# Second batch's layer-norm statistics shared between the Vector and Scalar engines, with an earlier normaliser and a reordered value-tile matmul loop

A Trainium2 kernel in raw Bass, reviewed for correctness before it was run.

## The reference

~~~python
import numpy as np
import jax
import jax.numpy as jnp
def _softmax(x, axis=-1):
    return jax.nn.softmax(x, axis=axis)
def _gelu(x):
    return jax.nn.gelu(x, approximate=True)
def _silu(x):
    return jax.nn.silu(x)
def _sigmoid(x):
    return jax.nn.sigmoid(x)
def _layernorm(x, axis=-1, eps=1e-5):
    m = jnp.mean(x, axis=axis, keepdims=True)
    v = jnp.var(x, axis=axis, keepdims=True)
    return (x - m) / jnp.sqrt(v + eps)
def _scatter_add(tgt, idx, src, axis=0):
    return tgt.at[idx].add(src)
def _segment_sum(src, seg, n):
    return jax.ops.segment_sum(src, seg, n)
kernel_name = 'mk_adj_preln_d1_adj_1024_ce7db2'
def setup_inputs(seed: int = 0):
    np.random.seed(seed)
    _w = jnp.asarray
    def _rec_inputs():
        import jax
        import jax.numpy as jnp
        _gk = jax.random.key(seed)
        x = -0.0003929 + 0.9999 * jax.random.normal(jax.random.fold_in(_gk, 1), (32, 512, 1024), jnp.float32)
        _w = (1.0 + jnp.arange(512, dtype=jnp.float32)) ** -0.5
        _w = _w / _w.mean()
        _pij = jnp.clip(0.0078125 * _w[:, None] * _w[None, :], 0.0, 1.0)
        _a = jax.random.uniform(jax.random.fold_in(_gk, 2), (512, 512)) < _pij
        _a = jnp.logical_or(_a, jnp.swapaxes(_a, -1, -2))
        _a = jnp.logical_or(_a, jnp.eye(512, dtype=bool))
        _af = _a.astype(jnp.float32)
        _af = _af * jax.random.uniform(jax.random.fold_in(_gk, 3), (512, 512), jnp.float32, 0.05, 0.198159)
        adj = _af
        return x, adj
    x, adj = _rec_inputs()
    def _L0_gnn_setup():
        import jax, jax.numpy as jnp
        import numpy as np
        NEG_SLOPE = 0.01
        key = jax.random.key(seed)
        k1, k2, k3, k4, k5 = jax.random.split(key, 5)
        B, C, N, O = (32, 512, 1024, 512)
        x = jax.random.normal(k1, (B, C, N), dtype=jnp.float32)
        wq = jax.random.normal(k2, (C,), dtype=jnp.float32) * (1.0 / np.sqrt(C))
        wk = jax.random.normal(k3, (C,), dtype=jnp.float32) * (1.0 / np.sqrt(C))
        wm = jax.random.normal(k4, (O, C), dtype=jnp.float32) * (1.0 / np.sqrt(C))
        bm = jax.random.normal(k5, (O,), dtype=jnp.float32) * 0.01
        return {'x': x, 'wq': wq, 'wk': wk, 'wm': wm, 'bm': bm}
    _L0_gnn_all = _L0_gnn_setup()
    _L0_gnn_in = {k: v for k, v in _L0_gnn_all.items() if k in ('wq', 'wk', 'bm', )}
    del _L0_gnn_all
    return {
        "x": x,
        "adj": adj,
        "L0_gnn_wq": _L0_gnn_in["wq"],
        "L0_gnn_wk": _L0_gnn_in["wk"],
        "L0_gnn_bm": _L0_gnn_in["bm"],
    }
def reference(x, adj, L0_gnn_wq, L0_gnn_wk, L0_gnn_bm):
    import jax
    import jax.numpy as jnp
    def _L0_gnn_ref(x, wq, wk, wm, bm):
        import jax, jax.numpy as jnp
        import numpy as np
        NEG_SLOPE = 0.01
        q = jnp.einsum('c,bcn->bn', wq, x)
        k = jnp.einsum('c,bcn->bn', wk, x)
        scores = q[:, None, :] + k[:, :, None]
        scores = jnp.where(scores > 0, scores, NEG_SLOPE * scores)
        att = jax.nn.softmax(scores, axis=-1)
        agg = jnp.einsum('bcn,bmn->bcm', x, att)
        out = jnp.einsum('oc,bcm->bom', wm, agg) + bm[None, :, None]
        return jax.nn.relu(out)
    h = jnp.maximum(_layernorm(x, axis=-1), 0.0)
    x = x + _L0_gnn_ref(h, L0_gnn_wq, L0_gnn_wk, adj, L0_gnn_bm)
    return x
_drawn_inputs = setup_inputs
def setup_inputs(seed=0):
    import zlib
    import numpy as np
    out = dict(_drawn_inputs(seed))
    spreads = {}
    factors = {'L0_gnn_wq': 8.0, 'L0_gnn_wk': 8.0, 'L0_gnn_bm': 6.631}
    for name, (base, spread) in spreads.items():
        noise = np.random.default_rng([zlib.crc32(name.encode()), seed]).standard_normal(out[name].shape)
        drawn = base * np.exp(spread * noise) if base else spread * noise
        out[name] = jnp.asarray(drawn.astype(out[name].dtype))
    for name, factor in factors.items():
        out[name] = (out[name] * factor).astype(out[name].dtype)
    return out
~~~

## The kernel before

This version passed the check below.

Parts that the change does not touch are left out, as marked.

~~~python
from contextlib import ExitStack
import concourse.bass as bass
from concourse import mybir
F32 = mybir.dt.float32
F16 = mybir.dt.float16
I32 = mybir.dt.int32
ALU = mybir.AluOpType
ACT = mybir.ActivationFunctionType
AX = mybir.AxisListType
P = 128
H_SCALE = 2.0 ** 10
P_SCALE = 2.0 ** 15
V_BITS = 2.0 ** 9
Q_BITS = 2.0 ** 12
EPS = 1e-5
LEAK = 0.01
NEWTON = 3
RATIO_CAP = 80.0
def gnn_layer(nc, x, adj, wq, wk, bm, out):
    B, C, N = x.shape
    O = adj.shape[0]
    CT, NT, OT = C // P, N // P, O // P
    HALF = N // 2
    U = 2 * OT
    G = 2 * NT
    RING = 3
    OH = O // 2
    QK = 2
    MIX = 4
    assert C == O == 512 and HALF == 512 and B % 2 == 0 and B >= 8
    PAIRS = B // 2 - 1
    with ExitStack() as ctx:
        def sb(name, shape, dt=F32):
            return ctx.enter_context(nc.sbuf_tensor(name, shape, dt))
        def bank(name):
            return ctx.enter_context(nc.psum_tensor(name, [P, 512], F32))
        def sem(name):
            return ctx.enter_context(nc.semaphore(name))
        xs = sb("xs", [P, CT, N])
        h_hi = sb("h_hi", [P, 2, CT, N], F16)
        h_lo = sb("h_lo", [P, 2, CT, N], F16)
        h32 = sb("h32", [P, 2, N])
        v_hi = sb("v_hi", [P, 2, NT, O], F16)
        v_lo = sb("v_lo", [P, 2, NT, O], F16)
        p_hi = sb("p_hi", [P, 2, NT, HALF], F16)
        p_lo = sb("p_lo", [P, 2, NT, HALF], F16)
        ab_row = sb("ab_row", [P, 2, N])
        den_row = sb("den_row", [P, 2, N])
        den_out = sb("den_out", [P, N])
        y = sb("y", [P, 2, HALF])
        res = sb("res", [P, U, HALF])
        wmT_hi = sb("wmT_hi", [P, CT, 2, OH + QK], F16)
        wmT_lo = sb("wmT_lo", [P, CT, 2, OH + QK], F16)
        wm_nat = sb("wm_nat", [P, OT, C])
        ident = sb("ident", [P, P])
        bias_o = sb("bias_o", [P, OT])
        unscale_o = sb("unscale_o", [P, OT])
        unscale_q = sb("unscale_q", [P, 2])
        x_second = res[:, :, :].rearrange("p (c h) n -> p c (h n)", h=2)
        scrap_wm = den_row[:, :, :].rearrange("p r (h c) -> p (r h) c", h=2)
        wqk_pad = sb("wqk_pad", [P, P])
        wqk_col = sb("wqk_col", [P, 2, CT])
        scrap_wqk = sb("scrap_wqk", [P, 2, CT])
        wqk_part = sb("wqk_part", [P, 2])
        ones = sb("ones", [P, P])
        rows = sb("rows", [P, OT + 2])
        pow2 = sb("pow2", [P, OT + 2])
        inv2 = sb("inv2", [P, OT + 2])
        stats = sb("stats", [P, CT, 2, 6])
        moments = sb("moments", [P, CT, 2])
        var_eps = sb("var_eps", [P, CT])
        rstd = sb("rstd", [P, CT])
        half_y2 = sb("half_y2", [P, CT])
        t_y = sb("t_y", [P, CT])
        ln_scale = sb("ln_scale", [P, 2, CT])
        ln_shift = sb("ln_shift", [P, 2, CT])
        qk4 = sb("qk4", [P, NT, QK])
        qk = sb("qk", [P, 2, NT])
        qmax_p = sb("qmax_p", [P, 1])
        qmax = sb("qmax", [P, 1])
        logs = sb("logs", [P, 3, NT])
        cols = sb("cols", [P, 2, 3, NT])
        den_part = sb("den_part", [P, 2, NT])
        den = sb("den", [P, NT])
        ab_pad = sb("ab_pad", [P, P])
        ab_col = ab_pad[:, 0:2 * NT].rearrange("p (r t) -> p r t", r=2)
        ab_t = sb("ab_t", [2 * NT, P])
        den_dram = nc.dram_tensor("den_rows", (2, P, NT), F32, kind="Internal").ap()
        ab_dram = nc.dram_tensor("ab_rows", (2, NT, P), F32, kind="Internal").ap()
        pair = [ctx.enter_context(nc.psum_tensor(f"pair{i}", [P, 2, 512], F32)) for i in range(2)]
        mix = [pair[i // 2][:, i % 2, :] for i in range(MIX)]
        ring = [bank(f"p_ring{i}") for i in range(RING)]
# ... lines 93 to 95 left out
        wqkT_ps = small[:, 256:256 + P]
        sums_ps = small[:, 64:64 + QK]
        qk_ps = small[:, 0:NT * QK].rearrange("p (t i) -> p t i", i=QK)
        qk_lo_ps = small[:, 32:32 + NT * QK].rearrange("p (t i) -> p t i", i=QK)
        ab_ps = small[:, 128:128 + P]
        qmax_ps = small[:, 384:384 + P]
        s_wv = sem("wq_wk_rows_loaded")
        s_wp = sem("wq_wk_pad_zeroed")
        s_wqT = sem("wq_wk_transposed")
        s_wcp = sem("wq_wk_columns_ready")
        s_bl = sem("bias_loaded")
        s_on = sem("ones_ready")
        s_ws = sem("wq_wk_sums")
        s_w = [sem(f"wm_loaded_{i}") for i in range(OT)]
        s_x = [sem(f"x_loaded_{c}") for c in range(CT)]
        s_x1 = [sem(f"x1_loaded_{c}") for c in range(CT)]
        s_xr = [sem(f"x_residual_loaded_{k}") for k in range(U)]
        s_id = sem("identity_ready")
        s_abs = sem("abs_sums")
        s_su = sem("scaling_chain")
        s_wc = sem("wqk_chain")
        s_un = sem("unscales_ready")
        s_wqk = sem("wqk_ready")
        s_wm = [sem(f"wm_scaled_{i}") for i in range(2)]
        s_wt = sem("wmT_transposed")
        s_wh = sem("wmT_hi_ready")
        s_wl = sem("wmT_lo_ready")
        s_ln = sem("ln_chain")
        s_hhi = sem("h_hi_ready")
        s_h32 = sem("h32_ready")
        s_h32f = sem("first_h32_upper_channels")
        s_hlo = sem("h_split")
        s_qk = sem("first_qk_done")
        s_qf = sem("first_qk_copied")
        s_qc = sem("q_chain")
        s_qmT = sem("qmax_spread")
        s_exp = sem("exponentials")
        s_dw = sem("den_rows_written")
        s_dr = sem("den_rows_loaded")
        s_dn = sem("denominator_chain")
        s_aw = sem("ab_rows_written")
        s_ar = [sem(f"ab_rows_loaded_{i}") for i in range(2)]
        s_az = sem("ab_pad_zeroed")
        s_aT = sem("ab_transposed")
        s_at = sem("ab_rows_copied")
        s_lk = sem("leak_ready")
        s_p = sem("weight_ready")
        s_phi = sem("p_hi_ready")
        s_plo = sem("p_lo_ready")
        s_v = sem("v_psum_done")
# ... lines 146 to 151 left out
        def nxt(b, by=1):
            j = b[1] + by
            return (b[0] + j // 2, j % 2)
        def at(b, batch):
            return isinstance(b[0], int) and b == batch
        def cnt(b, per, n):
# ... lines 158 to 162 left out
        LN_OPS = 3 + 3 * NEWTON + 2 + 1
        Q_OPS = 7
        DEN_PARTS = 2
        DEN_LEN = N // DEN_PARTS
        D_OPS = NT * DEN_PARTS + 3
        block = ctx.enter_context(nc.Block())
        @block.sync
        def _(sp):
# ... lines 171 to 195 left out
            def load_ab_rows(b):
                sp.wait_ge(s_aw, cnt(b, 16, 16))
                for hf in range(2):
                    nodes = slice(hf * HALF, (hf + 1) * HALF)
                    sp.dma_start(ab_row[:, :, nodes],
                                 ab_dram.rearrange("r t p -> r (t p)")[:, nodes].partition_broadcast(P)).then_inc(s_ar[hf], 16)
            for c in range(CT):
                sp.dma_start(xs[:, c, :], channels(first, c)).then_inc(s_x[c], 16)
            for ot in range(OT):
                sp.dma_start(wm_nat[:, ot, :], adj[ot * P:(ot + 1) * P, :]).then_inc(s_w[ot], 16)
            for c in range(CT):
                sp.dma_start(x_second[:, c, :], channels(second, c)).then_inc(s_x1[c], 16)
            write_den_rows(first)
            load_den_rows(first)
# ... lines 210 to 245 left out
        def _(pe):
# ... lines 247 to 264 left out
            def first_qk(nt, lower):
                nodes = slice(nt * P, (nt + 1) * P)
                for ct in range(CT):
# ... lines 268 to 270 left out
                    else:
                        pe.matmul(qk_ps[:, nt, :], h_hi[:, 0, ct, nodes], w_hi, start=(ct == 0), stop=False)
                        mm = pe.matmul(qk_ps[:, nt, :], h_hi[:, 0, ct, nodes], w_lo, start=False, stop=(ct == CT - 1))
                return mm
            def first_pass(nt, ct, h, w, start=False, stop=False):
                for half in range(2):
                    mm = pe.matmul(pair[nt % 2][:, half, 0:OH], h[:, 0, ct, nt * P:(nt + 1) * P], w[:, ct, half, 0:OH],
                                   start=start, stop=stop)
                return mm
            def first_tiles():
                for ct in range(CT):
                    pe.wait_ge(s_hhi, ct + 1)
                    pe.wait_ge(s_wh, ct + 1)
                    first_pass(0, ct, h_hi, wmT_hi, start=(ct == 0))
                pe.wait_ge(s_wqk, 2)
                for nt in range(NT):
                    mm = first_qk(nt, False)
                mm.then_inc(s_qk, 1)
                for ct in range(CT):
                    pe.wait_ge(s_wl, ct + 1)
                    first_pass(0, ct, h_hi, wmT_lo)
                for ct in range(CT):
                    first_pass(1, ct, h_hi, wmT_hi, start=(ct == 0))
                pe.wait_ge(s_hlo, CT)
                for nt in range(NT):
                    mm = first_qk(nt, True)
                mm.then_inc(s_qk, 1)
                for ct in range(CT):
                    mm = first_pass(0, ct, h_lo, wmT_hi, stop=(ct == CT - 1))
                mm.then_inc(s_v, 1)
                for ct in range(CT):
                    first_pass(1, ct, h_hi, wmT_lo)
                spread_qmax(first)
                for ct in range(CT):
                    mm = first_pass(1, ct, h_lo, wmT_hi, stop=(ct == CT - 1))
                mm.then_inc(s_v, 1)
            def second_pass(nt, ct, h, w, start=False, stop=False):
                for half, cols_of in enumerate((OH + QK, OH)):
                    mm = pe.matmul(pair[nt % 2][:, half, 0:cols_of], h[:, 1, ct, nt * P:(nt + 1) * P], w[:, ct, half, 0:cols_of],
                                   start=start, stop=stop)
                return mm
            def second_tiles():
                for nt in range(2):
                    pe.wait_ge(s_vlo[nt], NT // 2)
                    for ct in range(CT):
                        pe.wait_ge(s_hhi, CT + ct + 1)
                        second_pass(nt, ct, h_hi, wmT_hi, start=(ct == 0))
                        second_pass(nt, ct, h_hi, wmT_lo)
                for nt in range(2):
                    for ct in range(CT):
                        pe.wait_ge(s_hlo, CT + ct + 1)
                        mm = second_pass(nt, ct, h_lo, wmT_hi, stop=(ct == CT - 1))
                    mm.then_inc(s_v, 1)
            def spread_qmax(b):
                pe.wait_ge(s_qc, cnt(b, Q_OPS, 3))
                pe.transpose(qmax_ps, qmax_p[:, 0:1].to_broadcast([P, P]), ident[:, :]).then_inc(s_qmT, 1)
            def transpose_ab(b):
                if at(b, first):
                    pe.wait_ge(s_az, 1)
                pe.wait_ge(s_dn, cnt(b, D_OPS, D_OPS))
                pe.transpose(ab_ps, ab_pad[:, :], ident[:, :]).then_inc(s_aT, 1)
            def v_tile(b, nt):
                if nt == 0:
                    pe.wait_ge(s_hlo, cnt(b, CT, CT))
                if nt < 2:
                    for i in range(2):
                        wait(pe, s_y[i], cnt(b, U // 2, nt + 3 - U))
                else:
                    pe.wait_ge(s_vlo[nt % 2], cnt(b, NT // 2, nt // 2))
                ps, nodes = pair[nt % 2], slice(nt * P, (nt + 1) * P)
                for half, cols_of in enumerate((OH + QK, OH)):
                    for ct in range(CT):
                        hi, lo = h_hi[:, b[1], ct, nodes], h_lo[:, b[1], ct, nodes]
                        bank, w_hi, w_lo = ps[:, half, 0:cols_of], wmT_hi[:, ct, half, 0:cols_of], wmT_lo[:, ct, half, 0:cols_of]
                        pe.matmul(bank, hi, w_hi, start=(ct == 0), stop=False)
                        pe.matmul(bank, hi, w_lo, start=False, stop=False)
                        mm = pe.matmul(bank, lo, w_hi, start=False, stop=(ct == CT - 1))
                mm.then_inc(s_v, 1)
            def unit(b, k, one, two):
                hf, ot = divmod(k, OT)
                if k >= MIX:
                    pe.wait_ge(s_y[k % 2], cnt(b, U // 2, (k - MIX) // 2 + 1))
                elif one:
                    pe.wait_ge(s_vlo[k // 2], cnt(nxt(b), NT // 2, NT // 2))
                else:
                    pe.wait_ge(s_y[k % 2], cnt(b, U // 2, (k + MIX) // 2 + 1 - U // 2))
                ps, chans = mix[k % MIX], slice(ot * P, (ot + 1) * P)
                for nt in range(NT):
                    if one and (k, nt) == ((MIX + 2, 4) if at(b, first) else (MIX + 1, 5 if two else 3)):
                        transpose_ab(nxt(b))
                    if one and (k, nt) == ((1, 2) if at(b, first) else (0, 3)):
                        spread_qmax(nxt(b))
                    if k == 0 and nt < 2:
                        pe.wait_ge(s_vlo[nt], cnt(b, NT // 2, NT // 2))
                    if ot == 0:
                        pe.wait_ge(s_plo, cnt(b, G, NT * hf + nt + 1))
                    pe.matmul(ps[:, :], v_hi[:, b[1], nt, chans], p_hi[:, hf, nt, :], start=(nt == 0), stop=False)
                    pe.matmul(ps[:, :], v_hi[:, b[1], nt, chans], p_lo[:, hf, nt, :], start=False, stop=False)
                    mm = pe.matmul(ps[:, :], v_lo[:, b[1], nt, chans], p_hi[:, hf, nt, :],
                                   start=False, stop=(nt == NT - 1))
                mm.then_inc(s_acc, 1)
# ... lines 372 to 398 left out
        def _(act):
            def load_weights():
                act.wait_ge(s_wp, 1)
                for i, w in enumerate((wq, wk)):
                    act.dma_start(wqk_pad[i * CT:(i + 1) * CT, :], w.rearrange("(t p) -> t p", p=P)).then_inc(s_wv, 16)
            def load_bias():
                with nc.allow_non_contiguous_dma(reason="512 biases, once"):
                    act.dma_start(bias_o[:, :], bm.rearrange("(t p) -> p t", p=P)).then_inc(s_bl, 16)
            def absolute_sums():
                act.wait_ge(s_wqT, 1)
                act.activation(wqk_col[:, :, :], wqkT_ps[:, 0:2 * CT].rearrange("p (i t) -> p i t", i=2), ACT.Copy).then_inc(s_wcp, 1)
                for i in range(2):
                    act.activation(scrap_wqk[:, i, :], wqkT_ps[:, i * CT:(i + 1) * CT], ACT.Abs,
                                   accum_out=wqk_part[:, i:i + 1]).then_inc(s_abs, 1)
                for ot in range(OT):
                    act.wait_ge(s_w[ot], 16)
                    act.activation(scrap_wm[:, ot, :], wm_nat[:, ot, :], ACT.Abs,
                                   accum_out=rows[:, ot:ot + 1]).then_inc(s_abs, 1)
                load_bias()
            def weights_upper():
                for ct in range(CT):
                    act.wait_ge(s_wt, ct + 1)
                    act.activation(wmT_hi[:, ct, :, 0:OH], wmT_ps[ct].rearrange("p (h o) -> p h o", h=2), ACT.Copy).then_inc(s_wh, 1)
            def h_upper(b, ct):
                if ct == 0:
                    act.wait_ge(s_ln, cnt(b, LN_OPS, LN_OPS))
                    wait(act, s_v, cnt(b, NT, -NT))
                src = x_second if at(b, second) else xs
                act.activation(h_hi[:, b[1], ct, :], src[:, ct, :], ACT.Relu, bias=ln_shift[:, b[1], ct:ct + 1],
                               scale=ln_scale[:, b[1], ct:ct + 1]).then_inc(s_hhi, 1)
            def h_full(b, ct):
                wait(act, s_hlo, cnt(b, CT, ct - 1))
                src = x_second if at(b, second) else xs
                act.activation(h32[:, ct % 2, :], src[:, ct, :], ACT.Relu, bias=ln_shift[:, b[1], ct:ct + 1],
                               scale=ln_scale[:, b[1], ct:ct + 1]).then_inc(s_h32, 1)
            def h_full_first(ct):
                act.activation(ab_row[:, ct - 2, :], xs[:, ct, :], ACT.Relu, bias=ln_shift[:, 0, ct:ct + 1],
                               scale=ln_scale[:, 0, ct:ct + 1]).then_inc(s_h32f, 1)
            def exponentials(b):
                act.wait_ge(s_qc, cnt(b, Q_OPS, Q_OPS))
                act.activation(cols[:, b[1], 0:2, :], logs[:, 0:2, :], ACT.Exp).then_inc(s_exp, 1)
                act.activation(cols[:, b[1], 2, :], logs[:, 2, :], ACT.Exp, scale=1.0 - LEAK).then_inc(s_exp, 1)
            def leak(b, t):
                hf, nt = divmod(t, NT)
                if nt == 0:
                    act.wait_ge(s_ar[hf], cnt(b, 16, 16))
                if t == 0:
                    act.wait_ge(s_exp, cnt(b, 2, 1))
                wait(act, s_plo, cnt(b, G, t - RING + 1 if t >= RING else 0))
                act.activation(ring[t % RING][:, :], ab_row[:, 1, hf * HALF:(hf + 1) * HALF], ACT.Copy,
                               scale=cols[:, b[1], 1, nt:nt + 1]).then_inc(s_lk, 1)
            def p_upper(b, t):
                hf, nt = divmod(t, NT)
                act.wait_ge(s_p, cnt(b, G, t + 1))
                if nt == 0:
                    wait(act, s_acc, cnt(b, U, OT * (hf + 1) - U))
                act.activation(p_hi[:, hf, nt, :], ring[t % RING][:, :], ACT.Copy, scale=P_SCALE).then_inc(s_phi, 1)
            def v_upper(b, nt):
                act.wait_ge(s_v, cnt(b, NT, nt + 1))
                ps = pair[nt % 2]
                if not at(b, first):
                    act.activation(qk4[:, nt, :], ps[:, 0, OH:OH + QK], ACT.Copy)
                act.activation(v_hi[:, b[1], nt, :].rearrange("p (h o) -> p h o", h=2), ps[:, :, 0:OH], ACT.Copy,
                               scale=1.0 / H_SCALE).then_inc(s_vhi, 1)
            def relu(b, k):
                hf, ot = divmod(k, OT)
                if k == 0 and at(b, first):
                    act.wait_ge(s_un, 2)
                    act.wait_ge(s_bl, 16)
                act.wait_ge(s_acc, cnt(b, U, k + 1))
                wait(act, s_add, cnt(b, U, k - 1))
                act.activation(y[:, k % 2, :], mix[k % MIX][:, :], ACT.Relu, bias=bias_o[:, ot:ot + 1],
                               scale=unscale_o[:, ot:ot + 1]).then_inc(s_y[k % 2], 1)
            def period(b, one, two):
                h = nxt(b, 2)
# ... lines 474 to 499 left out
                if one:
                    n = nxt(b)
                    if at(b, first):
                        relu(b, 5)
                        relu(b, 6)
                    leak(n, 0)
                    leak(n, 1)
                    if at(b, first):
                        relu(b, 7)
                    for nt in range(NT):
                        p_upper(n, nt)
                        if nt < NT - 2:
                            leak(n, nt + 2)
                        if nt == 0 and not at(b, first):
                            relu(b, 5)
                        if nt == (1 if two else 3) and not at(b, first):
                            relu(b, 6)
                        if nt == (3 if two else 5) and not at(b, first):
                            relu(b, 7)
                        if two and nt in (4, 6):
                            v_upper(h, nt // 2 - 2)
                else:
                    relu(b, 5)
                    relu(b, 6)
                    relu(b, 7)
                if two:
                    for nt in range(2, NT):
                        v_upper(h, nt)
            load_weights()
            absolute_sums()
            for ct in range(CT):
                h_upper(first, ct)
            weights_upper()
            h_full_first(2)
            h_full_first(3)
            v_upper(first, 0)
            exponentials(first)
            for nt in range(1, 5):
                v_upper(first, nt)
            h_upper(second, 0)
            h_full(second, 0)
            v_upper(first, 5)
            h_upper(second, 1)
            h_full(second, 1)
            v_upper(first, 6)
            h_upper(second, 2)
            v_upper(first, 7)
            h_upper(second, 3)
            h_full(second, 2)
            h_full(second, 3)
            for nt in range(5):
                v_upper(second, nt)
            leak(first, 0)
            leak(first, 1)
            for nt in range(NT):
                p_upper(first, nt)
                if nt in (0, 2, 4):
                    v_upper(second, 5 + nt // 2)
# ... lines 558 to 567 left out
        def _(dve):
            def weight_scales():
                dve.wait_ge(s_abs, OT + 2)
                dve.wait_ge(s_ws, 1)
                dve.tensor_scalar(rows[:, 0:OT], rows[:, 0:OT], 1e-25, 1e30, ALU.max, ALU.min).then_inc(s_su, 1)
                dve.tensor_scalar(rows[:, OT:], sums_ps, 1e-25, 1e30, ALU.max, ALU.min).then_inc(s_su, 1)
                dve.wait_ge(s_su, 2)
                dve.tensor_scalar(pow2[:, :].bitcast(I32), rows[:, :].bitcast(I32), 0x7F800000, None,
                                  ALU.bitwise_and).then_inc(s_su, 1)
                dve.wait_ge(s_su, 3)
                dve.reciprocal(inv2[:, :], pow2[:, :]).then_inc(s_su, 1)
                dve.wait_ge(s_su, 4)
            def weights_lower(ct):
                dve.wait_ge(s_wh, ct + 1)
                dve.tensor_tensor(wmT_lo[:, ct, :, 0:OH], wmT_ps[ct].rearrange("p (h o) -> p h o", h=2),
                                  wmT_hi[:, ct, :, 0:OH], ALU.subtract).then_inc(s_wl, 1)
            def statistics(b, ct):
                if at(b, second):
                    src = x_second
                    dve.wait_ge(s_x1[ct], 16)
                else:
                    src = xs
                    dve.wait_ge(s_x[ct], 16 if at(b, first) else cnt(b, 16, 0))
                for s in range(2):
                    ins = dve.bn_stats(stats[:, ct, s, :], src[:, ct, s * HALF:(s + 1) * HALF])
                if ct == CT - 1:
                    ins.then_inc(s_ln, 1)
            def normaliser(b):
                n = [1]
                def link(ins):
                    ins.then_inc(s_ln, 1)
                    n[0] += 1
                    dve.wait_ge(s_ln, cnt(b, LN_OPS, n[0]))
                dve.wait_ge(s_ln, cnt(b, LN_OPS, 1))
                dve.memset(half_y2[:, :], 0.0)
                for ct in range(CT):
                    ins = dve.bn_aggr(moments[:, ct, :], stats[:, ct, :, :].rearrange("p s j -> p (s j)"))
                link(ins)
                link(dve.tensor_scalar(var_eps[:, :], moments[:, :, 1], EPS, None, ALU.add))
                link(dve.tensor_scalar(rstd[:, :].bitcast(I32), var_eps[:, :].bitcast(I32), -0.5, float(0x5F3759DF),
                                       ALU.mult, ALU.add))
                for _ in range(NEWTON):
                    link(dve.scalar_tensor_tensor(out=half_y2[:, :], in0=rstd[:, :], scalar=-0.5, in1=rstd[:, :],
                                                  op0=ALU.mult, op1=ALU.mult))
                    link(dve.tensor_tensor(t_y[:, :], half_y2[:, :], var_eps[:, :], ALU.mult))
                    link(dve.scalar_tensor_tensor(out=rstd[:, :], in0=t_y[:, :], scalar=1.5, in1=rstd[:, :],
                                                  op0=ALU.add, op1=ALU.mult))
                link(dve.tensor_scalar(ln_scale[:, b[1], :], rstd[:, :], H_SCALE, None, ALU.mult))
                dve.scalar_tensor_tensor(out=ln_shift[:, b[1], :], in0=moments[:, :, 0], scalar=-H_SCALE,
                                         in1=rstd[:, :], op0=ALU.mult, op1=ALU.mult).then_inc(s_ln, 1)
                assert n[0] + 1 == LN_OPS
            def h_full_first(ct):
                dve.wait_ge(s_ln, LN_OPS)
                dve.tensor_scalar(h32[:, ct, :], xs[:, ct, :], ln_scale[:, 0, ct:ct + 1],
                                  ln_shift[:, 0, ct:ct + 1], ALU.mult, ALU.add).then_inc(s_h32, 2)
            def h_lower_first(ct):
                dve.wait_ge(s_hhi, ct + 1)
                if ct < 2:
                    src = h32[:, ct, :]
                    dve.wait_ge(s_h32, 2 * (ct + 1))
                else:
                    src = ab_row[:, ct - 2, :]
                    dve.wait_ge(s_h32f, ct - 1)
                dve.scalar_tensor_tensor(out=h_lo[:, 0, ct, :], in0=src, scalar=0.0,
                                         in1=h_hi[:, 0, ct, :], op0=ALU.max, op1=ALU.subtract).then_inc(s_hlo, 1)
            def copy_ab(b):
                dve.wait_ge(s_aT, cnt(b, 1, 1))
                dve.tensor_copy(ab_t[:, :], ab_ps[0:2 * NT, :]).then_inc(s_at, 1)
            def h_lower(b, ct):
                dve.wait_ge(s_hhi, cnt(b, CT, ct + 1))
                dve.wait_ge(s_h32, cnt(b, CT, ct + 1))
                dve.tensor_tensor(h_lo[:, b[1], ct, :], h32[:, ct % 2, :], h_hi[:, b[1], ct, :],
                                  ALU.subtract).then_inc(s_hlo, 1)
            def q_link(b, n, ins):
                ins.then_inc(s_qc, 1)
                dve.wait_ge(s_qc, cnt(b, Q_OPS, n))
            def q_head(b):
                if at(b, first):
                    dve.wait_ge(s_qk, 2)
                    dve.tensor_copy(qk4[:, :, :], qk_ps).then_inc(s_qf, 1)
# ... lines 648 to 650 left out
                    dve.wait_ge(s_un, 1)
                else:
                    dve.wait_ge(s_vhi, cnt(b, NT, NT))
                q_link(b, 1, dve.tensor_scalar(qk[:, 0, :], qk4[:, :, 0], unscale_q[:, 0:1], None, ALU.mult))
                dve.tensor_scalar(qk[:, 1, :], qk4[:, :, 1], unscale_q[:, 1:2], None, ALU.mult).then_inc(s_qc, 1)
                dve.tensor_reduce(qmax_p[:, :], qk[:, 0, :], AX.X, ALU.max).then_inc(s_qc, 1)
            def q_tail(b):
                dve.wait_ge(s_qmT, cnt(b, 1, 1))
                q_link(b, 4, dve.tensor_reduce(qmax[:, :], qmax_ps, AX.X, ALU.max))
                dve.tensor_scalar(logs[:, 0, :], qk[:, 0, :], qmax[:, 0:1], None, ALU.subtract).then_inc(s_qc, 1)
                dve.tensor_scalar(logs[:, 1, :], qk[:, 0, :], qmax[:, 0:1], LEAK, ALU.subtract,
                                  ALU.mult).then_inc(s_qc, 1)
                dve.tensor_scalar(logs[:, 2, :], qk[:, 1, :], qmax[:, 0:1], RATIO_CAP, ALU.add,
                                  ALU.min).then_inc(s_qc, 1)
            def denominator(b, nt):
# ... lines 666 to 668 left out
                for part in range(DEN_PARTS):
# ... lines 670 to 673 left out
                    dve.scalar_tensor_tensor(out=den_out[:, nodes], in0=den_row[:, 0, nodes],
                                             scalar=cols[:, b[1], 2, nt:nt + 1], in1=den_row[:, 1, nodes],
                                             op0=ALU.mult, op1=ALU.max,
                                             accum_out=den_part[:, part, nt:nt + 1]).then_inc(s_dn, 1)
            def row_scales(b):
                dve.wait_ge(s_dn, cnt(b, D_OPS, NT * DEN_PARTS))
# ... lines 680 to 682 left out
                dve.wait_ge(s_dn, cnt(b, D_OPS, D_OPS - 1))
                dve.tensor_tensor(ab_col[:, 0, :], cols[:, b[1], 2, :], ab_col[:, 1, :], ALU.mult).then_inc(s_dn, 1)
            def weight(b, t):
                hf, nt = divmod(t, NT)
# ... lines 687 to 691 left out
                dve.scalar_tensor_tensor(out=ring[t % RING][:, :], in0=ab_row[:, 0, hf * HALF:(hf + 1) * HALF],
                                         scalar=cols[:, b[1], 0, nt:nt + 1], in1=ring[t % RING][:, :],
                                         op0=ALU.mult, op1=ALU.max).then_inc(s_p, 1)
            def p_lower(b, t):
                hf, nt = divmod(t, NT)
                dve.wait_ge(s_phi, cnt(b, G, t + 1))
                dve.scalar_tensor_tensor(out=p_lo[:, hf, nt, :], in0=ring[t % RING][:, :], scalar=P_SCALE,
                                         in1=p_hi[:, hf, nt, :], op0=ALU.mult, op1=ALU.subtract).then_inc(s_plo, 1)
            def v_lower(b, nt):
                dve.wait_ge(s_vhi, cnt(b, NT, nt + 1))
                dve.scalar_tensor_tensor(out=v_lo[:, b[1], nt, :].rearrange("p (h o) -> p h o", h=2),
                                         in0=pair[nt % 2][:, :, 0:OH], scalar=1.0 / H_SCALE,
                                         in1=v_hi[:, b[1], nt, :].rearrange("p (h o) -> p h o", h=2),
                                         op0=ALU.mult, op1=ALU.subtract).then_inc(s_vlo[nt % 2], 1)
            def half_0(b, two):
                weight(b, 0)
# ... lines 708 to 713 left out
            def early(b, one, two):
                h = nxt(b, 2)
                if one and not at(b, first):
                    q_head(nxt(b))
                weight(b, NT)
# ... lines 719 to 736 left out
            def late(b, one, two, three):
# ... lines 738 to 740 left out
                if two:
                    if three:
                        statistics(nxt(b, 3), 0)
                    for nt in range(2, NT):
                        v_lower(h, nt)
                        if three and 2 <= nt < 1 + CT:
                            statistics(nxt(b, 3), nt - 1)
                        if three and nt == 5:
                            normaliser(nxt(b, 3))
            for ct in range(CT):
                statistics(first, ct)
            normaliser(first)
            weight_scales()
            for ot in range(2):
                dve.tensor_scalar(wm_nat[:, ot, :], wm_nat[:, ot, :], inv2[:, ot:ot + 1], V_BITS,
                                  ALU.mult, ALU.mult).then_inc(s_wm[0], 1)
            h_full_first(0)
            h_full_first(1)
            h_lower_first(0)
            h_lower_first(1)
            for ct in range(CT):
                weights_lower(ct)
            h_lower_first(2)
            h_lower_first(3)
            statistics(second, 0)
            q_head(first)
            v_lower(first, 0)
            q_tail(first)
            v_lower(first, 1)
            statistics(second, 1)
            statistics(second, 2)
            v_lower(first, 2)
            statistics(second, 3)
            v_lower(first, 3)
            normaliser(second)
            v_lower(first, 4)
            denominator(first, 0)
            denominator(first, 1)
            v_lower(first, 5)
            denominator(first, 2)
            denominator(first, 3)
            v_lower(first, 6)
            h_lower(second, 0)
            v_lower(first, 7)
            h_lower(second, 1)
            denominator(first, 4)
            h_lower(second, 2)
            denominator(first, 5)
            h_lower(second, 3)
            denominator(first, 6)
            v_lower(second, 0)
            v_lower(second, 1)
            denominator(first, 7)
            row_scales(first)
            statistics((1, 0), 0)
            copy_ab(first)
            v_lower(second, 2)
            statistics((1, 0), 1)
            statistics((1, 0), 2)
            v_lower(second, 3)
            statistics((1, 0), 3)
            v_lower(second, 4)
            weight(first, 0)
            for nt in range(NT):
# ... lines 805 to 809 left out
                if nt == 4:
                    q_head(second)
            normaliser((1, 0))
            early((0, 0), True, True)
            late((0, 0), True, True, True)
# ... lines 815 to 834 left out
        def _(pool):
# ... lines 836 to 843 left out
            for ot in range(2, OT):
                pool.tensor_scalar(wm_nat[:, ot, :], wm_nat[:, ot, :], inv2[:, ot:ot + 1], V_BITS,
                                   ALU.mult, ALU.mult).then_inc(s_wm[1], 1)
            pool.wait_ge(s_wcp, 1)
            for i in range(2):
                pool.tensor_scalar(wqk_col[:, i, :], wqk_col[:, i, :], inv2[:, OT + i:OT + i + 1], Q_BITS,
                                   ALU.mult, ALU.mult).then_inc(s_wc, 1)
            pool.wait_ge(s_wc, 2)
            hi = wmT_hi[:, :, 0, OH:].rearrange("p t i -> p i t")
            lo = wmT_lo[:, :, 0, OH:].rearrange("p t i -> p i t")
            pool.tensor_copy(hi, wqk_col[:, :, :]).then_inc(s_wqk, 1)
            pool.wait_ge(s_wqk, 1)
            pool.tensor_tensor(lo, wqk_col[:, :, :], hi, ALU.subtract).then_inc(s_wqk, 1)
            pool.tensor_scalar(unscale_q[:, :], pow2[:, OT:OT + 2], 1.0 / (Q_BITS * H_SCALE), None,
                               ALU.mult).then_inc(s_un, 1)
            pool.tensor_scalar(unscale_o[:, :], pow2[:, 0:OT], 1.0 / (V_BITS * P_SCALE), None,
                               ALU.mult).then_inc(s_un, 1)
            def finish(b, k):
                pool.wait_ge(s_xr[k], cnt(b, 16, 16))
# ... lines 863 to 874 left out
_INS = ["x", "adj", "L0_gnn_wq", "L0_gnn_wk", "L0_gnn_bm"]
def kernel(**inputs):
# ... lines 877 to 882 left out
    for name in _INS:
        a = _np.ascontiguousarray(inputs[name])
        arrays[f"in_{name}_dram"] = a
        args.append(nc.dram_tensor(f"in_{name}_dram", a.shape, _mybir.dt.from_np(a.dtype), kind="ExternalInput").ap())
    shape = tuple(inputs["x"].shape)
    args.append(nc.dram_tensor("out_0_dram", shape, _mybir.dt.from_np(_np.dtype("float32")), kind="ExternalOutput").ap())
# ... lines 889 to 892 left out
~~~

## The change

The change shortens the start-up on the Vector engine by moving half of the second batch's layer-norm statistics to the Scalar engine. For channel tiles 2 and 3, a Copy with an accumulator output gives the sum, and a Square biased by the negated mean gives the centred sum of squares. One Vector instruction divides both by N into `moments`, so the second batch's normaliser can run earlier. `v_tile` now walks channel tiles outside and output halves inside, so both halves use the same `h` tile in turn.

~~~diff
--- before.py
+++ after.py
@@ -66,9 +66,12 @@
         rows = sb("rows", [P, OT + 2])
         pow2 = sb("pow2", [P, OT + 2])
         inv2 = sb("inv2", [P, OT + 2])
         stats = sb("stats", [P, CT, 2, 6])
+        p_scrap = p_hi[:, 0, 0:2, :].rearrange("p t n -> p (t n)")
         moments = sb("moments", [P, CT, 2])
+        sums = sb("sums", [P, 2, 2])
+        minus_mean = sb("minus_mean", [P, 2])
         var_eps = sb("var_eps", [P, CT])
         rstd = sb("rstd", [P, CT])
         half_y2 = sb("half_y2", [P, CT])
         t_y = sb("t_y", [P, CT])
@@ -120,8 +123,10 @@
         s_wt = sem("wmT_transposed")
         s_wh = sem("wmT_hi_ready")
         s_wl = sem("wmT_lo_ready")
         s_ln = sem("ln_chain")
+        s_mm = sem("second_means")
+        s_mo = sem("second_moments")
         s_hhi = sem("h_hi_ready")
         s_h32 = sem("h32_ready")
         s_h32f = sem("first_h32_upper_channels")
         s_hlo = sem("h_split")
@@ -337,11 +342,11 @@
                         wait(pe, s_y[i], cnt(b, U // 2, nt + 3 - U))
                 else:
                     pe.wait_ge(s_vlo[nt % 2], cnt(b, NT // 2, nt // 2))
                 ps, nodes = pair[nt % 2], slice(nt * P, (nt + 1) * P)
-                for half, cols_of in enumerate((OH + QK, OH)):
-                    for ct in range(CT):
-                        hi, lo = h_hi[:, b[1], ct, nodes], h_lo[:, b[1], ct, nodes]
+                for ct in range(CT):
+                    hi, lo = h_hi[:, b[1], ct, nodes], h_lo[:, b[1], ct, nodes]
+                    for half, cols_of in enumerate((OH + QK, OH)):
                         bank, w_hi, w_lo = ps[:, half, 0:cols_of], wmT_hi[:, ct, half, 0:cols_of], wmT_lo[:, ct, half, 0:cols_of]
                         pe.matmul(bank, hi, w_hi, start=(ct == 0), stop=False)
                         pe.matmul(bank, hi, w_lo, start=False, stop=False)
                         mm = pe.matmul(bank, lo, w_hi, start=False, stop=(ct == CT - 1))
@@ -433,8 +438,17 @@
                                scale=ln_scale[:, b[1], ct:ct + 1]).then_inc(s_h32, 1)
             def h_full_first(ct):
                 act.activation(ab_row[:, ct - 2, :], xs[:, ct, :], ACT.Relu, bias=ln_shift[:, 0, ct:ct + 1],
                                scale=ln_scale[:, 0, ct:ct + 1]).then_inc(s_h32f, 1)
+            def second_mean(i):
+                act.wait_ge(s_x1[2 + i], 16)
+                act.activation(p_scrap, x_second[:, 2 + i, :], ACT.Copy, accum_out=sums[:, i, 0:1]).then_inc(s_mm, 1)
+                act.wait_ge(s_mm, 2 * i + 1)
+                act.activation(minus_mean[:, i:i + 1], sums[:, i, 0:1], ACT.Copy, scale=-1.0 / N).then_inc(s_mm, 1)
+            def second_square(i):
+                act.wait_ge(s_mm, 2 * i + 2)
+                act.activation(p_scrap, x_second[:, 2 + i, :], ACT.Square, bias=minus_mean[:, i:i + 1],
+                               accum_out=sums[:, i, 1:2]).then_inc(s_mo, 1)
             def exponentials(b):
                 act.wait_ge(s_qc, cnt(b, Q_OPS, Q_OPS))
                 act.activation(cols[:, b[1], 0:2, :], logs[:, 0:2, :], ACT.Exp).then_inc(s_exp, 1)
                 act.activation(cols[:, b[1], 2, :], logs[:, 2, :], ACT.Exp, scale=1.0 - LEAK).then_inc(s_exp, 1)
@@ -531,9 +545,13 @@
                 h_upper(first, ct)
             weights_upper()
             h_full_first(2)
             h_full_first(3)
+            second_mean(0)
+            second_square(0)
+            second_mean(1)
             v_upper(first, 0)
+            second_square(1)
             exponentials(first)
             for nt in range(1, 5):
                 v_upper(first, nt)
             h_upper(second, 0)
@@ -589,9 +607,9 @@
                     src = xs
                     dve.wait_ge(s_x[ct], 16 if at(b, first) else cnt(b, 16, 0))
                 for s in range(2):
                     ins = dve.bn_stats(stats[:, ct, s, :], src[:, ct, s * HALF:(s + 1) * HALF])
-                if ct == CT - 1:
+                if ct == (1 if at(b, second) else CT - 1):
                     ins.then_inc(s_ln, 1)
             def normaliser(b):
                 n = [1]
                 def link(ins):
@@ -599,9 +617,12 @@
                     n[0] += 1
                     dve.wait_ge(s_ln, cnt(b, LN_OPS, n[0]))
                 dve.wait_ge(s_ln, cnt(b, LN_OPS, 1))
                 dve.memset(half_y2[:, :], 0.0)
-                for ct in range(CT):
+                if at(b, second):
+                    dve.wait_ge(s_mo, 2)
+                    dve.tensor_scalar(moments[:, 2:, :], sums[:, :, :], 1.0 / N, None, ALU.mult)
+                for ct in range(2 if at(b, second) else CT):
                     ins = dve.bn_aggr(moments[:, ct, :], stats[:, ct, :, :].rearrange("p s j -> p (s j)"))
                 link(ins)
                 link(dve.tensor_scalar(var_eps[:, :], moments[:, :, 1], EPS, None, ALU.add))
                 link(dve.tensor_scalar(rstd[:, :].bitcast(I32), var_eps[:, :].bitcast(I32), -0.5, float(0x5F3759DF),
@@ -767,13 +788,11 @@
             v_lower(first, 0)
             q_tail(first)
             v_lower(first, 1)
             statistics(second, 1)
-            statistics(second, 2)
+            normaliser(second)
             v_lower(first, 2)
-            statistics(second, 3)
             v_lower(first, 3)
-            normaliser(second)
             v_lower(first, 4)
             denominator(first, 0)
             denominator(first, 1)
             v_lower(first, 5)
~~~

## The check

The check is the build for the chip, then a run in the instruction-level simulator with its race detector on. The run must end, and the outputs must be finite and agree with the reference within bounds. The ways it can end:

A. it passes
B. a data race: two accesses to the same memory (SBUF, PSUM or DRAM) that nothing orders, a PSUM bank conflict among them
C. a semaphore race: a wait that different increments can meet, or an increment or clear that is not ordered with a wait and can change what the wait sees
D. deadlock or hang: instructions wait on each other for ever, whether the build finds the cycle, the simulator stops, or the run times out
E. NaN or inf turns up in an output or on the way
F. wrong values: finite, but they differ from the reference by more than the check allows
G. a read of memory that was never written or still holds another tile's data, or an access out of bounds
H. the build refuses the kernel: no space, an operand or instruction that the hardware rules do not allow, or a check of the builder such as low-precision accumulation
I. the chip stops the program with an error

## The review, before the run

**v_tile reorder.** The two halves live in the two banks of `pair[nt % 2]`, each with its own `start=(ct == 0)`. Interleaving two open groups is therefore safe, because they never share a bank. Within a bank the sum order is unchanged. The waits on `s_y[0]`, `s_y[1]` or `s_vlo` precede the first matmul and cover both banks. The final `mm` is still the last PE instruction of the tile.

**s_ln counts.** `statistics(second, 1)` now gives the one increment, followed by 13 links and the final `ln_shift`, so the total is still `LN_OPS` = 15. `normaliser(second)` starts at 16, after everything of `first`. `moments` and `half_y2` are therefore free.

**s_mm and s_mo.** The `s_mm` increments come from ACT alone, in order 1, 2, 3, 4. The waits are 1, 2, 3, 4 (`2 * i + 1`, `2 * i + 2`). `s_mo` reaches 2 after both squares, and DVE waits for 2 before reading `sums`. Both reads of `sums[:, i, 0:1]` and `minus_mean` follow a wait.

**Deadlock.** `second_square(1)` needs `s_x1[3]`, which SP issues without waits, and `v_upper(first, 0)`, which needs only `s_v` = 1. DVE reaches `s_mo` after `v_lower(first, 1)`. That needs `exponentials(first)`, whose `q_tail(first)` is already issued. No cycle.

**x_second.** DVE no longer waits on `s_x1[2]` and `s_x1[3]`, but ACT does so itself before reading them. Tiles 0 and 1 reach ACT through `s_ln`.

**Layout and numerics.** `sums` and `moments[:, 2:, :]` are both [P, 2, 2], as (sum, centred squares) to (mean, variance). The FP16 output is discarded and the accumulator is FP32. Squares of unit-normal data do not overflow FP16. All of `sums` is written before it is read. The SBUF growth is a few bytes.

**p_scrap against its owner.** `p_upper(first, 0)` and `p_upper(first, 1)` write the same bytes later. They wait on `s_p`, which DVE raises after its `s_mo` wait. Ordered.

**p_scrap against itself.** This place deserves the least trust. Four ACT instructions write the same 1024 FP16 elements:

1. `second_mean(0)` Copy, raising `s_mm` to 1
2. `second_square(0)` Square, raising `s_mo` to 1
3. `second_mean(1)` Copy, raising `s_mm` to 3
4. `second_square(1)` Square, raising `s_mo` to 2

From 1 to 2 there is `wait_ge(s_mm, 2)`, and from 3 to 4 there is `wait_ge(s_mm, 4)`. Between 2 and 3 stands only `act.wait_ge(s_x1[2 + i], 16)`, a DMA semaphore that says nothing about the Square. ACT never waits on `s_mo`. Two full-row writes to the same bytes are thus consecutive engine instructions with no completion wait between them.

Off PE, program order on one engine is not treated as completion elsewhere in this kernel. Each dependent DVE step in `normaliser` waits on its own engine's semaphore. Older accumulator scrap avoids the overlap: `scrap_wqk[:, i, :]` and `scrap_wm[:, ot, :]` take a slice per instruction. `den_out` is split into `DEN_PARTS` with an `s_dn` increment per write, which fits a wait on the earlier write, though those lines are not shown. No visible line shows two overlapping non-PE writes left without a wait.

The scrap values are never read, so the numbers would be right. A detector that demands ordering of overlapping writes would still report write-after-write. A slice per `i`, or `act.wait_ge(s_mo, i)` in `second_mean`, would close it. The remaining doubt is whether the detector accepts in-order writes from one engine.

Smaller doubt: the builder could object to an accumulator output beside an FP16 main output, since earlier uses were all FP32.

Chances: A 27%, B 62%, C 2%, D 2%, E 1%, F 2%, G 1%, H 3%, I 0%.

Forecast: B

## The result

The version failed with a data race.

~~~text
RaceCondition: Single-core race (core 0)
WRITE(p_hi) without proper synchronization with prior op WRITE(p_hi) which is Activation instruction #23, but this WRITE is only synchronized with Activation instructions through #22.
Prior Instruction I-3531 : ACT Activation wait:S[second_means]>=2 out=[dt.float16@p_hi_set:[[8192, 128], [1, 1024]], dt.float32@sums_set+1:[[4, 128], [1, 1]]] in=[dt.float32@res_set+2048:[[4096, 128], [1, 1024]], dt.float32@minus_mean_set:[[2, 128], [1, 1]], 1, 0] func=ActivationFunctionType.Square  update:S[second_moments]++1
Current Instruction I-3533 : ACT Activation wait:S[x1_loaded_3]>=16 out=[dt.float16@p_hi_set:[[8192, 128], [1, 1024]], dt.float32@sums_set+2:[[4, 128], [1, 1]]] in=[dt.float32@res_set+3072:[[4096, 128], [1, 1024]], 0, 1, 0] func=ActivationFunctionType.Copy  update:S[second_means]++1
~~~

## The repair

A later version passed the same check. Against the failing version:

~~~diff
--- before.py
+++ after.py
@@ -61,19 +61,19 @@
         wqk_pad = sb("wqk_pad", [P, P])
         wqk_col = sb("wqk_col", [P, 2, CT])
         scrap_wqk = sb("scrap_wqk", [P, 2, CT])
         wqk_part = sb("wqk_part", [P, 2])
         ones = sb("ones", [P, P])
         rows = sb("rows", [P, OT + 2])
         pow2 = sb("pow2", [P, OT + 2])
         inv2 = sb("inv2", [P, OT + 2])
         stats = sb("stats", [P, CT, 2, 6])
-        p_scrap = p_hi[:, 0, 0:2, :].rearrange("p t n -> p (t n)")
+        p_scrap = p_hi[:, :, 0:4, :].rearrange("p h (i t) n -> p h i (t n)", i=2)
         moments = sb("moments", [P, CT, 2])
         sums = sb("sums", [P, 2, 2])
         minus_mean = sb("minus_mean", [P, 2])
         var_eps = sb("var_eps", [P, CT])
         rstd = sb("rstd", [P, CT])
         half_y2 = sb("half_y2", [P, CT])
         t_y = sb("t_y", [P, CT])
         ln_scale = sb("ln_scale", [P, 2, CT])
         ln_shift = sb("ln_shift", [P, 2, CT])
@@ -435,24 +435,24 @@
                 wait(act, s_hlo, cnt(b, CT, ct - 1))
                 src = x_second if at(b, second) else xs
                 act.activation(h32[:, ct % 2, :], src[:, ct, :], ACT.Relu, bias=ln_shift[:, b[1], ct:ct + 1],
                                scale=ln_scale[:, b[1], ct:ct + 1]).then_inc(s_h32, 1)
             def h_full_first(ct):
                 act.activation(ab_row[:, ct - 2, :], xs[:, ct, :], ACT.Relu, bias=ln_shift[:, 0, ct:ct + 1],
                                scale=ln_scale[:, 0, ct:ct + 1]).then_inc(s_h32f, 1)
             def second_mean(i):
                 act.wait_ge(s_x1[2 + i], 16)
-                act.activation(p_scrap, x_second[:, 2 + i, :], ACT.Copy, accum_out=sums[:, i, 0:1]).then_inc(s_mm, 1)
+                act.activation(p_scrap[:, 0, i, :], x_second[:, 2 + i, :], ACT.Copy, accum_out=sums[:, i, 0:1]).then_inc(s_mm, 1)
                 act.wait_ge(s_mm, 2 * i + 1)
                 act.activation(minus_mean[:, i:i + 1], sums[:, i, 0:1], ACT.Copy, scale=-1.0 / N).then_inc(s_mm, 1)
             def second_square(i):
                 act.wait_ge(s_mm, 2 * i + 2)
-                act.activation(p_scrap, x_second[:, 2 + i, :], ACT.Square, bias=minus_mean[:, i:i + 1],
+                act.activation(p_scrap[:, 1, i, :], x_second[:, 2 + i, :], ACT.Square, bias=minus_mean[:, i:i + 1],
                                accum_out=sums[:, i, 1:2]).then_inc(s_mo, 1)
             def exponentials(b):
                 act.wait_ge(s_qc, cnt(b, Q_OPS, Q_OPS))
                 act.activation(cols[:, b[1], 0:2, :], logs[:, 0:2, :], ACT.Exp).then_inc(s_exp, 1)
                 act.activation(cols[:, b[1], 2, :], logs[:, 2, :], ACT.Exp, scale=1.0 - LEAK).then_inc(s_exp, 1)
             def leak(b, t):
                 hf, nt = divmod(t, NT)
                 if nt == 0:
                     act.wait_ge(s_ar[hf], cnt(b, 16, 16))
@@ -561,18 +561,19 @@
             h_full(second, 1)
             v_upper(first, 6)
             h_upper(second, 2)
             v_upper(first, 7)
             h_upper(second, 3)
             h_full(second, 2)
             h_full(second, 3)
             for nt in range(5):
                 v_upper(second, nt)
+            act.wait_ge(s_mo, 2)
             leak(first, 0)
             leak(first, 1)
             for nt in range(NT):
                 p_upper(first, nt)
                 if nt in (0, 2, 4):
                     v_upper(second, 5 + nt // 2)
                 if nt < NT - 2:
                     leak(first, nt + 2)
             period((0, 0), True, True)
~~~

## Which parts matter

Each of these was run through the same check:

- the repair without its part at lines 570 to 570 (from `leak(first, 0)`) of the failing version: passed the check
- only the part of the repair at lines 70 to 70 (from `p_scrap = p_hi[:, 0, 0:2, :].rearrange("p t n -> p (t n)")`) of the failing version: was refused by the build ("AssertionError: activation free size mismatch: AP[0] has 4096 elements per partition, AP[1] has 1024 elements per partition /   line 908, in kernel: gnn_layer(nc, *args) /   line 403, in gnn_layer: @block.scalar")
- only the part of the repair at lines 444 to 444 (from `act.activation(p_scrap, x_second[:, 2 + i, :], ACT.Copy, accum_out=sum`) of the failing version: was refused by the build ("IndexError: too many indices for AP: access pattern is 2-dimensional, but 4 were indexed /   line 908, in kernel: gnn_layer(nc, *args) /   line 403, in gnn_layer: @block.scalar")
- only the part of the repair at lines 449 to 449 (from `act.activation(p_scrap, x_second[:, 2 + i, :], ACT.Square, bias=minus_`) of the failing version: was refused by the build ("IndexError: too many indices for AP: access pattern is 2-dimensional, but 4 were indexed /   line 908, in kernel: gnn_layer(nc, *args) /   line 403, in gnn_layer: @block.scalar")
- the repair without its part at lines 70 to 70 (from `p_scrap = p_hi[:, 0, 0:2, :].rearrange("p t n -> p (t n)")`) of the failing version: was refused by the build ("IndexError: too many indices for AP: access pattern is 2-dimensional, but 4 were indexed /   line 909, in kernel: gnn_layer(nc, *args) /   line 403, in gnn_layer: @block.scalar")
- the repair without its part at lines 444 to 444 (from `act.activation(p_scrap, x_second[:, 2 + i, :], ACT.Copy, accum_out=sum`) of the failing version: was refused by the build ("AssertionError: activation free size mismatch: AP[0] has 4096 elements per partition, AP[1] has 1024 elements per partition /   line 909, in kernel: gnn_layer(nc, *args) /   line 403, in gnn_layer: @block.scalar")

## Why

**The fault.** In the failing version `p_scrap` is one fixed region, `p_hi[:, 0, 0:2, :]`, of 1024 FP16 elements per partition. The `out=` pattern `[[8192, 128], [1, 1024]]` of both printed instructions is exactly this region. Four Scalar-engine instructions write it: the accumulating Copy of `second_mean(i)` and the Square of `second_square(i)`, for `i` = 0 and 1.

The program order on that engine is `second_mean(0)`, `second_square(0)`, `second_mean(1)`, `v_upper(first, 0)`, `second_square(1)`.

- Copy 0 to Square 0 is ordered by `act.wait_ge(s_mm, 2 * i + 2)`, which is 2. Both increments behind that value come from `second_mean(0)`.
- Copy 1 to Square 1 is ordered in the same way by the value 4.
- Square 0 to Copy 1 is not ordered. Square 0 announces its end only on `s_mo`, and the Scalar engine never waits on `s_mo`. Copy 1 waits only on `s_x1[3]`, a load semaphore that says nothing about Square 0.

**The numbers in the message.** If the Scalar engine's DMA starts are counted with its activations, the sequence is:

- 2 starts in `load_weights`
- 7 activations and 1 start in `absolute_sums`
- 4 in `h_upper`
- 4 in `weights_upper`
- 2 in `h_full_first`

That makes 20. The Copy of `second_mean(0)` is then 21, its `minus_mean` instruction 22, and Square 0 is 23. This fits the message: `wait_ge(s_mm, 2)` proves completion through 22, and the next write to the same bytes proves nothing about 23. The counting rule is inferred from this fit; the tool does not state it.

For these Scalar-engine writes the detector therefore does not take program order as completion. It demands a wait between them, even though both come from the same engine. This does not extend to every engine: the accumulating matmuls of `v_tile` write one bank in turn with no wait between them, and versions with them passed.

**The repair.** `p_scrap` becomes a view with indices `h` and `i`. The Copy writes `p_scrap[:, 0, i, :]` and the Square writes `p_scrap[:, 1, i, :]`. Per partition the four regions of `p_hi` start at elements 0, 1024, 4096 and 5120, each 1024 long, so no two overlap. The conflict is removed rather than hidden: among these four writes there is no longer an overlapping pair to order.

The redefinition of the view and the new indices in the two activations belong together. Each of the three alone was refused by the build. So was the repair without the view, and so was the repair without the Copy's index. The repair without the Square's index alone was not run.

The added `act.wait_ge(s_mo, 2)` before `leak(first, 0)` is not needed: the repair without it passed. The ordering it would give already exists. `normaliser(second)` waits for `s_mo` = 2, `weight(first, 0)` follows it on the Vector engine and raises `s_p`, and `p_upper` waits on `s_p` before overwriting `p_hi`.

The reordered `v_tile` loop, the changed `s_ln` increment, the shortened normaliser and the FP16 scrap output beside an FP32 accumulator are all kept by the repair, which passed. They have nothing to do with the failure.

**Not settled.** Other cures are plausible: one slice per `i`, or `act.wait_ge(s_mo, i)` at the head of `second_mean`. Neither was run. The second would also make the Scalar engine wait for Square 0 before starting Copy 1.

## On a chip

From the code shown, this pair should do no harm on a chip: the scrap values are never read, and `p_upper` overwrites those bytes before `p_lower` or the matmuls read them, behind the `s_mo` to `s_p` chain. The Trainium skill's PSUM page also describes the ScalarE queue as strict FIFO. Nothing was run on a chip, so this rests on the code and that page only.

## The review in hindsight

The review was right and named the exact pair. The deciding step was to list the four writes to `p_scrap` in Scalar-engine order and ask of each neighbouring pair which wait lies between them: "Between 2 and 3 stands only `act.wait_ge(s_x1[2 + i], 16)`, a DMA semaphore that says nothing about the Square." The tool's message is that sentence with instruction numbers.

It also did not stop at the fact that nobody reads the scrap. It compared the new code with the older accumulator scrap, `scrap_wqk[:, i, :]` and `scrap_wm[:, ot, :]`, which takes a slice per instruction, and drew from this how strict the detector is likely to be.

Its clearance of the later overwrite by `p_upper` through `s_mo` and `s_p` was confirmed by the run that passed without the extra wait. Its small doubt about an FP16 main output beside an accumulator output was answered by the build accepting it. No real flaw shows. The two cures it offered were not run.

## What to carry to other kernels

When a change adds instructions whose main output is thrown away and only the accumulator is wanted, list every write to the scrap region in engine order and find the wait between each overlapping pair. The race detector used here reported two overlapping Scalar-engine writes because no wait proved the first complete, even though nothing reads the bytes. A wait on the semaphore of a load that does not itself depend on the first write does not order them, nor does a wait by another engine that the writing engine does not in turn wait for. Giving each instruction its own slice of a buffer that is idle at that time passed the check here without any further wait, because the buffer's next writer was already ordered after all four; that order has to be checked as well.
